# Residual plus relative-position attention gated by a top-1 mixture of experts

A Trainium2 kernel in Tile, and a series of changes to it. Each change is traced through the code, then its result is given.

The kernel normalises the tokens, routes each to one expert, projects Q, K and V into DRAM, and runs the experts on gathered rows. Attention then walks 128 query chunks of 128 rows under `tc.manual_schedule()`: each iteration `n` has a few steps, and each step emits score matmuls into five `sp` PSUM slots, their drains, a list of small tasks, and some `far_values` matmuls bounded by a column credit. Near keys (`band`) take relative-position scores that are skewed through `qr_d`, while far keys use exponentials kept in `ex` tiles. Each unit of four chunks ends in `close_values` and four `finish` stages, which normalise, project, gate and store. The first pass shifts by the band maximum only; `flag` repeats the attention with the full maximum if any sum reaches `GREATEST`.

## The inputs

The reference program's inputs, by name, type and shape:

~~~text
L0_attn_x: float32 [2, 2048, 256]
L0_attn_Wq: float32 [256, 256]
L0_attn_bq: float32 [256]
L0_attn_Wk: float32 [256, 256]
L0_attn_bk: float32 [256]
L0_attn_Wv: float32 [256, 256]
L0_attn_bv: float32 [256]
L0_attn_Wo: float32 [256, 256]
L0_attn_bo: float32 [256]
L0_attn_rel_k: float32 [257, 16]
L0_attn_rel_v: float32 [257, 16]
L0_ffn_W1: float32 [8, 256, 1024]
L0_ffn_W2: float32 [8, 1024, 256]
L0_ffn_Wg: float32 [256, 8]
L0_ffn_bg: float32 [8]
~~~

## The kernel

This version passes the check below.

~~~python
from contextlib import ExitStack
import concourse.bass as bass
import concourse.tile as tile
from concourse import mybir
from concourse._compat import with_exitstack
from concourse.masks import make_identity
F32 = mybir.dt.float32
I32 = mybir.dt.int32
AF = mybir.ActivationFunctionType
ALU = mybir.AluOpType
AX = mybir.AxisListType
PSUM = bass.MemoryType.PSUM
DRAM = bass.MemoryType.DRAM
P = 128
HEADS = 16
HD = 16
HG = 4
NG = HEADS // HG
ONE = 30
RIGHT = 31
SUM = 16
MASS = 17
VW = MASS + 1
LOW = -3.0e38
GREATEST = 1e20
EPS = 1e-5
TB = 512
TE = 256
@with_exitstack
def attn_moe_gate_kernel(
    ctx: ExitStack,
    tc: tile.TileContext,
    x: bass.AP,
    wq: bass.AP,
    wk: bass.AP,
    wv: bass.AP,
    wo: bass.AP,
    bq: bass.AP,
    bk: bass.AP,
    bv: bass.AP,
    bo: bass.AP,
    relk: bass.AP,
    relk_cols: bass.AP,
    ones_rows: bass.AP,
    relv: bass.AP,
    relv_ends: bass.AP,
    relv_cols: bass.AP,
    w1: bass.AP,
    w2: bass.AP,
    wg: bass.AP,
    bg: bass.AP,
    out: bass.AP,
):
    nc = tc.nc
    B, S, D = x.shape
    T = B * S
    E, _, H = w1.shape
    ND, NH, NT = D // P, H // P, T // P
    NC, NQ = S // P, S // TB
    CB = TB // P
    xf = x.flatten_outer_dims()
    of = out.flatten_outer_dims()
    const = ctx.enter_context(tc.tile_pool(name="const", bufs=1))
    dram = ctx.enter_context(tc.tile_pool(name="dram", bufs=1, space=DRAM))
    ident = const.tile([P, P], F32, name="ident")
    make_identity(nc, ident)
    eps_t = const.tile([P, 1], F32, name="eps_t")
    nc.vector.memset(eps_t, EPS)
    wg_t = const.tile([P, ND, E], F32, name="wg_t")
    nc.sync.dma_start(out=wg_t, in_=wg.rearrange("(k p) e -> p k e", p=P))
    bg_t = const.tile([P, E], F32, name="bg_t")
    nc.sync.dma_start(out=bg_t, in_=bg.partition_broadcast(P))
    rank = const.tile([P, E], F32, name="rank")
    for e in range(E):
        nc.vector.memset(rank[:, e : e + 1], float(E - e))
    def load(name, shape, src):
        t = const.tile(shape, F32, name=name)
        nc.gpsimd.dma_start(out=t, in_=src)
        return t
    wq_t = load("wq_t", [P, ND, D], wq.rearrange("(k p) m -> p k m", p=P))
    wk_t = load("wk_t", [P, ND, D], wk.rearrange("(k p) m -> p k m", p=P))
    wv_t = load("wv_t", [P, ND, D], wv.rearrange("(k p) m -> p k m", p=P))
    bq_t = load("bq_t", [P, ND], bq)
    bk_t = load("bk_t", [P, ND], bk)
    bvl = load("bvl", [P, HEADS, HD], bv.partition_broadcast(P))
    rkc = load("rkc", [P, 2], relk_cols)
    rve = load("rve", [P, 2, HD], relv_ends.partition_broadcast(P))
    NE = T // TE + E - 1
    AE = TE // P
    gate_d = dram.tile([P, NT * D], F32, name="gate_d")
    xs_d = dram.tile([NE * TE, D], F32, name="xs_d")
    ys_d = dram.tile([NE * TE, D], F32, name="ys_d")
    q_d = dram.tile([D, T], F32, name="q_d")
    qx_d = dram.tile([2 * HEADS, T], F32, name="qx_d")
    k_d = dram.tile([D, T], F32, name="k_d")
    v_d = dram.tile([B * NG * P, NC * HG * VW], F32, name="v_d")
    slot = const.tile([P, NT], I32, name="slot")
    expert = const.tile([P, NE], I32, name="expert")
    with (
        tc.tile_pool(name="ln", bufs=6) as lnp,
        tc.tile_pool(name="ln1", bufs=1) as ln1,
        tc.tile_pool(name="proj", bufs=2) as prp,
        tc.tile_pool(name="lnps", bufs=3, space=PSUM) as lnps,
        tc.tile_pool(name="lgps", bufs=1, space=PSUM) as lgps,
        tc.tile_pool(name="pps", bufs=4, space=PSUM) as pps,
    ):
        xnT = ln1.tile([P, ND, T], F32, name="xnT")
        xn = ln1.tile([P, NT, D], F32, name="xn")
        plog = lgps.tile([P, NT, E], F32, name="plog")
        for i in range(T // TB):
            xt = lnp.tile([P, CB, D], F32, name="xt")
            nc.sync.dma_start(
                out=xt, in_=xf[i * TB : (i + 1) * TB, :].rearrange("(c p) d -> p c d", p=P)
            )
            st = lnp.tile([P, CB, 6], F32, name="st")
            mv = lnp.tile([P, CB, 2], F32, name="mv")
            for c in range(CB):
                nc.vector.bn_stats(out=st[:, c, :], in_=xt[:, c, :])
                nc.vector.bn_aggr(out=mv[:, c, :], in_=st[:, c, :])
            sd = lnp.tile([P, CB], F32, name="sd")
            nc.scalar.activation(sd, mv[:, :, 1], AF.Sqrt, bias=eps_t)
            rs = lnp.tile([P, CB], F32, name="rs")
            nc.vector.reciprocal(rs, sd)
            for c in range(CB):
                nc.vector.tensor_scalar(
                    xn[:, i * CB + c, :],
                    xt[:, c, :],
                    mv[:, c, 0:1],
                    rs[:, c : c + 1],
                    ALU.subtract,
                    ALU.mult,
                )
            for k in range(ND):
                ps = lnps.tile([P, CB, P], F32, name="tps")
                for c in range(CB):
                    nc.tensor.transpose(ps[:, c, :], xn[:, i * CB + c, k * P : (k + 1) * P], ident)
                nc.scalar.copy(
                    xnT[:, k, i * TB : (i + 1) * TB], ps.rearrange("p c q -> p (c q)")
                )
            for c in range(CB):
                t = i * CB + c
                for k in range(ND):
                    nc.tensor.matmul(
                        plog[:, t, :],
                        lhsT=xnT[:, k, t * P : (t + 1) * P],
                        rhs=wg_t[:, k, :],
                        start=(k == 0),
                        stop=(k == ND - 1),
                    )
        zrow = ln1.tile([P, 2, D], F32, name="zrow")
        nc.gpsimd.memset(zrow, 0.0)
        for i in range(NE * TE // (2 * P)):
            nc.sync.dma_start(
                out=xs_d[i * 2 * P : (i + 1) * 2 * P, :].rearrange("(a p) d -> p a d", p=P), in_=zrow
            )
        lg = ln1.tile([P, NT, E], F32, name="lg")
        nc.vector.tensor_tensor(
            lg, plog, bg_t.unsqueeze(1).to_broadcast([P, NT, E]), ALU.add
        )
        top = ln1.tile([P, NT, 1], F32, name="top")
        nc.vector.tensor_reduce(top, lg, AX.X, ALU.max)
        key = ln1.tile([P, NT, E], F32, name="key")
        nc.vector.tensor_tensor(key, lg, top.to_broadcast([P, NT, E]), ALU.is_equal)
        nc.vector.tensor_tensor(
            key, key, rank.unsqueeze(1).to_broadcast([P, NT, E]), ALU.mult
        )
        top2 = ln1.tile([P, NT, 1], F32, name="top2")
        nc.vector.tensor_reduce(top2, key, AX.X, ALU.max)
        onehot = ln1.tile([P, NT, E], F32, name="onehot")
        nc.vector.tensor_tensor(onehot, key, top2.to_broadcast([P, NT, E]), ALU.is_equal)
        before = ln1.tile([P, P], F32, name="before")
        nc.gpsimd.memset(before, 1.0)
        nc.gpsimd.affine_select(
            out=before, in_=before, compare_op=ALU.is_ge, fill=0.0, base=-1,
            pattern=[[1, P]], channel_multiplier=-1,
        )
        ones = ln1.tile([P, P], F32, name="ones")
        nc.gpsimd.memset(ones, 1.0)
        flat = onehot.rearrange("p t e -> p (t e)")
        pr = lnps.tile([P, NT, E], F32, name="tps")
        nc.tensor.matmul(pr.rearrange("p t e -> p (t e)"), lhsT=before, rhs=flat, start=True, stop=True)
        pt = lnps.tile([P, NT, E], F32, name="tps")
        nc.tensor.matmul(pt.rearrange("p t e -> p (t e)"), lhsT=ones, rhs=flat, start=True, stop=True)
        tot = ln1.tile([P, NT, E], F32, name="tot")
        nc.vector.tensor_copy(tot, pt)
        run = tot
        step = 1
        while step < NT:
            nxt = ln1.tile([P, NT, E], F32, name=f"run{step}")
            nc.vector.tensor_copy(nxt[:, :step, :], run[:, :step, :])
            nc.vector.tensor_tensor(nxt[:, step:, :], run[:, step:, :], run[:, : NT - step, :], ALU.add)
            run, step = nxt, step * 2
        ni = ln1.tile([P, E], I32, name="ni")
        nc.vector.tensor_scalar(ni, run[:, NT - 1, :], float(TE - 1), None, ALU.add)
        bits = TE.bit_length() - 1
        nc.vector.tensor_scalar(ni, ni, bits, bits, ALU.arith_shift_right, ALU.logical_shift_left)
        ends = ln1.tile([P, E], F32, name="ends")
        nc.vector.tensor_copy(ends, ni)
        first = ln1.tile([P, E], F32, name="first")
        nc.vector.memset(first[:, 0:1], 0.0)
        for e in range(1, E):
            nc.vector.tensor_copy(first[:, e : e + 1], ends[:, e - 1 : e])
            nc.vector.tensor_tensor(
                ends[:, e : e + 1], ends[:, e : e + 1], ends[:, e - 1 : e], ALU.add
            )
        at = ln1.tile([P, NT, E], F32, name="at")
        nc.vector.tensor_tensor(at, run, tot, ALU.subtract)
        nc.vector.tensor_tensor(at, pr, at, ALU.add)
        nc.vector.tensor_tensor(at, at, first.unsqueeze(1).to_broadcast([P, NT, E]), ALU.add)
        nc.vector.tensor_tensor(at, at, onehot, ALU.mult)
        slotf = ln1.tile([P, NT, 1], F32, name="slotf")
        nc.vector.tensor_reduce(slotf, at, AX.X, ALU.add)
        nc.vector.tensor_copy(slot, slotf[:, :, 0])
        begin = ln1.tile([P, NE], F32, name="begin")
        nc.gpsimd.iota(
            begin, pattern=[[TE, NE]], base=0, channel_multiplier=0,
            allow_small_or_imprecise_dtypes=True,
        )
        over = ln1.tile([P, NE, E], F32, name="over")
        nc.vector.tensor_tensor(
            over,
            ends.unsqueeze(1).to_broadcast([P, NE, E]),
            begin.unsqueeze(2).to_broadcast([P, NE, E]),
            ALU.is_le,
        )
        expf = ln1.tile([P, NE, 1], F32, name="expf")
        nc.vector.tensor_reduce(expf, over, AX.X, ALU.add)
        nc.vector.tensor_scalar(expert, expf[:, :, 0], float(E - 1), None, ALU.min)
        scattered = []
        for t in range(NT):
            put = nc.gpsimd.indirect_dma_start(
                out=xs_d,
                out_offset=bass.IndirectOffsetOnAxis(ap=slot[:, t : t + 1], axis=0),
                in_=xn[:, t, :],
                in_offset=None,
            ).ins
            if scattered:
                tc.declare_no_dep(put, scattered[-1], reason="slots differ")
            scattered.append(put)
        nc.vector.tensor_scalar(bq_t, bq_t, HD**-0.5, None, ALU.mult)
        nc.vector.tensor_scalar(bk_t, bk_t, rkc[:, 0:1], None, ALU.add)
        nc.vector.tensor_tensor(
            bvl, bvl, rve[:, 0:1, :].to_broadcast([P, HEADS, HD]), ALU.add
        )
        right = ln1.tile([P, HEADS], F32, name="right")
        nc.vector.tensor_tensor(
            right, rkc[:, 1:2].to_broadcast([P, HEADS]), rkc[:, 0:1].to_broadcast([P, HEADS]),
            ALU.subtract,
        )
        rights = []
        for a in range(ND):
            r = ln1.tile([P, HEADS], F32, name=f"right{a}")
            nc.gpsimd.affine_select(
                out=r, in_=right, compare_op=ALU.is_ge, fill=0.0, base=a * P,
                pattern=[[-HD, HEADS]], channel_multiplier=1,
            )
            nc.gpsimd.affine_select(
                out=r, in_=r, compare_op=ALU.is_ge, fill=0.0, base=HD - 1 - a * P,
                pattern=[[HD, HEADS]], channel_multiplier=-1,
            )
            rights.append(r)
        zq = ln1.tile([HEADS, TB], F32, name="zq")
        nc.gpsimd.memset(zq, 0.0)
        qx_heads = qx_d.rearrange("(h two) t -> h two t", two=2)
        vts = []
        for n in range(2):
            vt = ln1.tile([P, CB, HEADS, VW], F32, name=f"vt{n}")
            nc.gpsimd.memset(vt, 1.0)
            vts.append(vt)
        for i in range(T // TB):
            cols = slice(i * TB, (i + 1) * TB)
            def project(w, a, bias, scale, dst, name):
                ps = pps.tile([P, TB], F32, name="pp")
                for k in range(ND):
                    nc.tensor.matmul(
                        ps,
                        lhsT=w[:, k, a * P : (a + 1) * P],
                        rhs=xnT[:, k, cols],
                        start=(k == 0),
                        stop=(k == ND - 1),
                    )
                t = prp.tile([P, TB], F32, name=name)
                nc.scalar.activation(t, ps, AF.Identity, bias=bias[:, a : a + 1], scale=scale)
                nc.sync.dma_start(out=dst[a * P : (a + 1) * P, cols], in_=t)
                return t
            qs = [project(wq_t, a, bq_t, HD**-0.5, q_d, f"q{a}") for a in range(ND)]
            ps = pps.tile([HEADS, TB], F32, name="pp")
            for a in range(ND):
                nc.tensor.matmul(ps, lhsT=rights[a], rhs=qs[a], start=(a == 0), stop=(a == ND - 1))
            rt = prp.tile([HEADS, TB], F32, name="rt")
            nc.scalar.copy(rt, ps)
            nc.sync.dma_start(out=qx_heads[:, 1, cols], in_=rt)
            nc.sync.dma_start(out=qx_heads[:, 0, cols], in_=zq)
            for a in range(ND):
                project(wk_t, a, bk_t, 1.0, k_d, f"k{a}")
            vt = vts[i % 2]
            for half in range(2):
                ps = pps.tile([P, 2, HEADS, HD], F32, name="pp")
                for c in range(2):
                    t0 = i * TB + (2 * half + c) * P
                    for k in range(ND):
                        nc.tensor.matmul(
                            ps[:, c, :, :],
                            lhsT=xnT[:, k, t0 : t0 + P],
                            rhs=wv_t[:, k, :],
                            start=(k == 0),
                            stop=(k == ND - 1),
                        )
                nc.vector.tensor_tensor(
                    vt[:, 2 * half : 2 * half + 2, :, :HD],
                    ps,
                    bvl.unsqueeze(1).to_broadcast([P, 2, HEADS, HD]),
                    ALU.add,
                )
            b, c0 = divmod(i * CB, NC)
            for g in range(NG):
                G = b * NG + g
                nc.sync.dma_start(
                    out=v_d[G * P : (G + 1) * P, c0 * HG * VW : (c0 + CB) * HG * VW].rearrange(
                        "p (c j x) -> p c j x", c=CB, j=HG
                    ),
                    in_=vt[:, :, g * HG : (g + 1) * HG, :],
                )
    wo_t = load("wo_t", [P, NG, D], wo.rearrange("(g p) m -> p g m", p=P))
    bo_t = load("bo_t", [P, D], bo.partition_broadcast(P))
    relk_t = load("relk_t", [P, TB], relk)
    rvd = load("rvd", [P, 2, HD], relv.rearrange("(a p) d -> p a d", p=P))
    rvc = load("rvc", [P, 2], relv_cols)
    ones_r = load("ones_r", [P, 1], ones_rows)
    vdiff = const.tile([P, 1], F32, name="vdiff")
    nc.vector.tensor_tensor(vdiff, rvc[:, 1:2], rvc[:, 0:1], ALU.subtract)
    with (
        tc.tile_pool(name="setup", bufs=1) as sup,
        tc.tile_pool(name="setupps", bufs=2, space=PSUM) as supps,
    ):
        into = sup.tile([P, HG, 32], F32, name="into")
        nc.gpsimd.memset(into, 0.0)
        for j in range(HG):
            nc.vector.tensor_copy(
                into[32 * j : 32 * j + 32, j, MASS : MASS + 1], vdiff[32 * j : 32 * j + 32, :]
            )
        for g in range(NG):
            ps = supps.tile([P, D], F32, name="so")
            nc.tensor.matmul(
                ps, lhsT=into.rearrange("p j i -> p (j i)"), rhs=wo_t[:, g, :], start=True, stop=True
            )
            nc.vector.tensor_tensor(wo_t[:, g, :], ps, wo_t[:, g, :], ALU.add)
    rel0 = const.tile([P, 1], F32, name="rel0")
    nc.vector.tensor_copy(rel0, relk_t[:, 0:1])
    nc.vector.tensor_scalar(relk_t, relk_t, rel0, None, ALU.subtract)
    nc.vector.tensor_tensor(rvd, rvd, rve[:, 0:1, :].to_broadcast([P, 2, HD]), ALU.subtract)
    q_homes, k_homes = [], []
    for n in range(3):
        t = const.tile([P, TB], F32, name=f"q{n}")
        nc.gpsimd.memset(t, 0.0)
        q_homes.append(t)
    for n in range(2):
        t = const.tile([P, S], F32, name=f"kT{n}")
        nc.vector.tensor_copy(t, ones_r.to_broadcast([P, S]))
        k_homes.append(t)
    NCH = B * NG * NC
    NU = NCH // CB
    stat = const.tile([P, NCH, HG, 2], F32, name="stat")
    nc.gpsimd.memset(stat, LOW)
    recs = const.tile([P, NU, CB, HG], F32, name="recs")
    zeros = const.tile([P, HG, P], F32, name="zeros")
    nc.gpsimd.memset(zeros, 0.0)
    mass = const.tile([P, 32], F32, name="mass")
    nc.gpsimd.memset(mass, 0.0)
    nc.gpsimd.memset(mass[:, MASS : MASS + 1], 1.0)
    shifts = []
    for n in range(2 * CB):
        z = const.tile([P, HG, 32], F32, name=f"shift{n}")
        nc.gpsimd.memset(z, 0.0)
        shifts.append(z)
    qr_d = []
    for n in range(3):
        z = dram.tile([P, HG * TB], F32, name=f"qr_d{n}")
        nc.sync.dma_start(out=z.rearrange("p (j r) -> p j r", r=TB)[:, :, :P], in_=zeros)
        qr_d.append(z)
    after = mybir.DependencyInfo(mybir.DependencyClass.Sync, mybir.DependencyReason.DATA)
    with (
        tc.tile_pool(name="wexp", bufs=2) as wep,
        tc.tile_pool(name="hid", bufs=2) as hidp,
        tc.tile_pool(name="xps", bufs=2, space=PSUM) as xps,
        tc.tile_pool(name="hps", bufs=4, space=PSUM) as hps,
        tc.tile_pool(name="yps", bufs=2, space=PSUM) as yps,
    ):
        for i in range(NE):
            e = nc.sync.value_load(expert[0:1, i : i + 1], min_val=0, max_val=E - 1)
            w1_t = wep.tile([P, ND, H], F32, name="w1_t")
            nc.sync.dma_start(
                out=w1_t, in_=w1[bass.ds(e, 1), :, :].rearrange("o (k p) h -> p (o k) h", p=P)
            )
            w2_t = wep.tile([P, NH, D], F32, name="w2_t")
            nc.sync.dma_start(
                out=w2_t, in_=w2[bass.ds(e, 1), :, :].rearrange("o (k p) d -> p (o k) d", p=P)
            )
            rows_i = slice(i * TE, (i + 1) * TE)
            xs = hidp.tile([P, AE, D], F32, name="xs")
            get = nc.scalar.dma_start(
                out=xs, in_=xs_d[rows_i, :].rearrange("(a p) d -> p a d", p=P)
            ).ins
            for put in scattered:
                tc.add_manual_dep(get, put.name, after, reason="xs_d")
            ps = xps.tile([P, ND, TE], F32, name="xp")
            for k in range(ND):
                for a in range(AE):
                    nc.tensor.transpose(
                        ps[:, k, a * P : (a + 1) * P], xs[:, a, k * P : (k + 1) * P], ident
                    )
            xsT = hidp.tile([P, ND, TE], F32, name="xsT")
            nc.vector.tensor_copy(xsT, ps)
            hT = hidp.tile([P, NH, TE], F32, name="hT")
            for h in range(0, NH, 2):
                ps = hps.tile([P, 2, TE], F32, name="hp")
                for n in range(2):
                    for k in range(ND):
                        nc.tensor.matmul(
                            ps[:, n, :],
                            lhsT=w1_t[:, k, (h + n) * P : (h + n + 1) * P],
                            rhs=xsT[:, k, :],
                            start=(k == 0),
                            stop=(k == ND - 1),
                        )
                nc.scalar.activation(hT[:, h : h + 2, :], ps, AF.Gelu_apprx_tanh)
            yp = yps.tile([P, AE, D], F32, name="yp")
            for a in range(AE):
                for h in range(NH):
                    nc.tensor.matmul(
                        yp[:, a, :],
                        lhsT=hT[:, h, a * P : (a + 1) * P],
                        rhs=w2_t[:, h, :],
                        start=(h == 0),
                        stop=(h == NH - 1),
                    )
            ys = hidp.tile([P, AE, D], F32, name="ys")
            nc.vector.tensor_copy(ys, yp)
            nc.scalar.dma_start(out=ys_d[rows_i, :].rearrange("(a p) d -> p a d", p=P), in_=ys)
    def chunk(c):
        return slice(c * P, (c + 1) * P)
    def attention(again):
        with ExitStack() as own:
            _attention(own, again)
    def _attention(own, again):
        accp = own.enter_context(tc.tile_pool(name="sacc", bufs=1))
        gop = own.enter_context(tc.tile_pool(name="gout", bufs=2))
        kvp = own.enter_context(tc.tile_pool(name="kv", bufs=2))
        qrp = own.enter_context(tc.tile_pool(name="qr", bufs=1))
        rp = own.enter_context(tc.tile_pool(name="r", bufs=3))
        bandp = own.enter_context(tc.tile_pool(name="band", bufs=2))
        wrtp = own.enter_context(tc.tile_pool(name="wrt", bufs=1))
        smp = own.enter_context(tc.tile_pool(name="small", bufs=2))
        exps = own.enter_context(tc.tile_pool(name="exps", bufs=18))
        finp = own.enter_context(tc.tile_pool(name="fin", bufs=2))
        outp = own.enter_context(tc.tile_pool(name="outp", bufs=1))
        scr = own.enter_context(tc.tile_pool(name="scr", bufs=3, space=DRAM))
        sps = own.enter_context(tc.tile_pool(name="sps", bufs=5, space=PSUM))
        avps = own.enter_context(tc.tile_pool(name="avps", bufs=1, space=PSUM))
        mps = own.enter_context(tc.tile_pool(name="mps", bufs=2, space=PSUM))
        own.enter_context(tc.manual_schedule())
        groups, units, chunks, accs = {}, {}, {}, {}
        def load_q(U):
            G, u = divmod(U, NQ)
            b, g = divmod(G, NG)
            q = q_homes[U % 3]
            t0 = b * S + u * TB
            for j in range(HG):
                h = g * HG + j
                nc.sync.dma_start(
                    out=q[32 * j : 32 * j + HD, :], in_=q_d[h * HD : (h + 1) * HD, t0 : t0 + TB]
                )
                nc.sync.dma_start(
                    out=q[32 * j + ONE : 32 * j + 32, :], in_=qx_d[2 * h : 2 * h + 2, t0 : t0 + TB]
                )
            units[U] = {"G": G, "c0": u * CB, "q": q}
        def load_kv(G):
            b, g = divmod(G, NG)
            kT = k_homes[G % 2]
            for j in range(HG):
                h = g * HG + j
                nc.sync.dma_start(
                    out=kT[32 * j : 32 * j + HD, :],
                    in_=k_d[h * HD : (h + 1) * HD, b * S : (b + 1) * S],
                )
            v = kvp.tile([P, NC, HG, VW], F32, name="v")
            nc.sync.dma_start(out=v.rearrange("p c j x -> p (c j x)"), in_=v_d[G * P : (G + 1) * P, :])
            groups[G] = {"kT": kT, "v": v}
        gates = {}
        def gate(i, stage):
            if stage == 0:
                yt = gates[i] = gop.tile([P, CB * D], F32, name="yt")
                for c in range(CB):
                    t = i * CB + c
                    nc.gpsimd.indirect_dma_start(
                        out=yt[:, c * D : (c + 1) * D],
                        out_offset=None,
                        in_=ys_d,
                        in_offset=bass.IndirectOffsetOnAxis(ap=slot[:, t : t + 1], axis=0),
                    )
                return
            yt = gates.pop(i)
            gt = gop.tile([P, CB * D], F32, name="gt2")
            nc.scalar.activation(gt, yt, AF.Tanh, scale=0.5)
            nc.gpsimd.tensor_scalar(gt, gt, 0.5, 0.5, ALU.mult, ALU.add)
            nc.gpsimd.tensor_tensor(gt, gt, yt, ALU.mult)
            nc.sync.dma_start(out=gate_d[:, i * CB * D : (i + 1) * CB * D], in_=gt)
        def chunk_of(n):
            if n not in chunks:
                un = units[n // CB]
                c = un["c0"] + n % CB
                lo, hi = max(c - 1, 0), min(c + 2, NC)
                far = [(a, True) for a in range(lo)] + [(a, False) for a in range(hi, NC)]
                chunks[n] = {
                    "un": un, "gr": groups[un["G"]], "c": c, "i": n % CB, "lo": lo, "hi": hi,
                    "f0": lo - c + 1, "f1": hi - c + 1, "far": far,
                }
            return chunks[n]
        def off_band(n):
            ch = chunk_of(n)
            q, kT, i = ch["un"]["q"], ch["gr"]["kT"], ch["i"]
            banks = -(-len(ch["far"]) // CB)
            most = smp.tile([P, HG, CB], F32, name="most")
            for s in range(banks):
                keys = ch["far"][s * CB : (s + 1) * CB]
                for j in range(HG):
                    ps = sps.tile([P, TB], F32, name="sp")
                    to = 0
                    for left in (True, False):
                        these = [a for a, side in keys if side == left]
                        if these:
                            rows, w = RIGHT if left else RIGHT + 1, len(these) * P
                            nc.tensor.matmul(
                                ps[:, to : to + w],
                                lhsT=q[32 * j : 32 * j + rows, chunk(i)],
                                rhs=kT[32 * j : 32 * j + rows, these[0] * P : these[0] * P + w],
                                start=True,
                                stop=True,
                            )
                            to += w
                    nc.vector.tensor_reduce(most[:, j, s : s + 1], ps[:, :to], AX.X, ALU.max)
            nc.vector.tensor_reduce(stat[:, n, :, 1:2], most[:, :, :banks], AX.X, ALU.max)
        def rel_scores(n, j):
            ch = chunk_of(n)
            if "qr" not in ch:
                ch["qr"] = qrp.tile([P, HG, 3 * P], F32, name="qr")
                ch["qrs"] = 0
            ps = sps.tile([P, TB], F32, name="sp")
            nc.tensor.matmul(
                ps[:, : 3 * P],
                lhsT=ch["un"]["q"][32 * j : 32 * j + 32, chunk(ch["i"])],
                rhs=relk_t[32 * j : 32 * j + 32, P:],
                start=True,
                stop=True,
            )
            def drain():
                nc.vector.tensor_copy(ch["qr"][:, j, :], ps[:, : 3 * P])
                ch["qrs"] += 1
                if ch["qrs"] < HG:
                    return
                d = qr_d[n % 3]
                nc.sync.dma_start(
                    out=d.rearrange("p (j r) -> p j r", r=TB)[:, :, P:], in_=ch["qr"]
                )
                ch["r"] = rp.tile([P, HG, 3 * P], F32, name="r")
                nc.sync.dma_start(
                    out=ch["r"],
                    in_=bass.AP(
                        d.tensor, d.offset + P - 1, [[HG * TB - 1, P], [TB, HG], [1, 3 * P]]
                    ),
                )
            return drain
        def band_scores(n, j):
            ch = chunk_of(n)
            f0, f1 = ch["f0"], ch["f1"]
            bw = (f1 - f0) * P
            ps = sps.tile([P, TB], F32, name="sp")
            nc.tensor.matmul(
                ps[:, :bw],
                lhsT=ch["un"]["q"][32 * j : 32 * j + RIGHT, chunk(ch["i"])],
                rhs=ch["gr"]["kT"][32 * j : 32 * j + RIGHT, ch["lo"] * P : ch["lo"] * P + bw],
                start=True,
                stop=True,
            )
            def drain():
                r = ch["r"][:, j, f0 * P : f1 * P]
                nc.vector.tensor_tensor_reduce(
                    out=r,
                    in0=ps[:, :bw],
                    in1=r,
                    scale=1.0,
                    scalar=LOW,
                    op0=ALU.add,
                    op1=ALU.max,
                    accum_out=stat[:, n, j, 0:1],
                )
                ch["raw"] = ch.get("raw", 0) + 1
                if ch["raw"] == HG:
                    nc.vector.tensor_reduce(
                        shifts[n % (2 * CB)][:, :, ONE : ONE + 1], stat[:, n, :, :], AX.X, ALU.max,
                        negate=True,
                    )
            return drain
        def band_weights(n, heads):
            ch = chunk_of(n)
            r, f0, f1 = ch["r"], ch["f0"], ch["f1"]
            for j in heads:
                nc.scalar.activation(
                    r[:, j, f0 * P : f1 * P],
                    r[:, j, f0 * P : f1 * P],
                    AF.Exp,
                    bias=shifts[n % (2 * CB)][:, j, ONE : ONE + 1],
                )
            if j < HG - 1:
                return
            if f0 > 0:
                nc.gpsimd.memset(r[:, :, : f0 * P], 0.0)
            if f1 < 3:
                nc.gpsimd.memset(r[:, :, f1 * P :], 0.0)
            d = scr.tile([P, HG * 3 * P], F32, name="w_d")
            nc.gpsimd.dma_start(out=d, in_=r.rearrange("p j k -> p (j k)"))
            ch["wr"] = bandp.tile([P, HG, 2 * P], F32, name="wr")
            nc.gpsimd.dma_start(
                out=ch["wr"],
                in_=bass.AP(d.tensor, d.offset, [[HG * 3 * P + 1, P], [3 * P, HG], [1, 2 * P]]),
            )
        def put_shifts(U):
            ps = mps.tile([P, TB], F32, name="mp")
            for i in range(CB):
                z = shifts[(U * CB + i) % (2 * CB)]
                nc.tensor.transpose(ps[:, chunk(i)], z.rearrange("p j i -> p (j i)"), ident)
            q = units[U]["q"]
            nc.vector.tensor_tensor(q, ps, q, ALU.add)
        def turn_band(n, part):
            ch = chunk_of(n)
            f0, f1 = ch["f0"], ch["f1"]
            nf = f1 - f0
            if part >= nf:
                return
            if part == 0:
                ch["wt"] = bandp.tile([P, HG * 3, P], F32, name="wt")
            ps = mps.tile([P, HG, P], F32, name="mp")
            for x in range(HG):
                j, f = divmod(part * HG + x, nf)
                nc.tensor.transpose(ps[:, x, :], ch["r"][:, j, chunk(f0 + f)], ident)
            dst = ch["wt"][:, part * HG : (part + 1) * HG, :]
            if part == 1:
                nc.scalar.copy(dst, ps)
            else:
                nc.vector.tensor_copy(dst, ps)
            if part == nf - 1 and f1 == 3:
                ch["wm"] = bandp.tile([P, HG, P], F32, name="wm")
                nc.gpsimd.affine_select(
                    out=ch["wm"],
                    in_=ch["wt"][:, : HG * nf, :].rearrange("p (j f) q -> p j f q", f=nf)[:, :, nf - 1, :],
                    compare_op=ALU.is_ge,
                    fill=0.0,
                    base=0,
                    pattern=[[0, HG], [-1, P]],
                    channel_multiplier=1,
                )
        def turn_rel(n, pair):
            ch = chunk_of(n)
            if pair == 0:
                ch["wrt"] = wrtp.tile([P, HG, 2, P], F32, name="wrt")
            ps = mps.tile([P, 2, 2, P], F32, name="mp")
            for jj in range(2):
                for a in range(2):
                    nc.tensor.transpose(ps[:, jj, a, :], ch["wr"][:, 2 * pair + jj, chunk(a)], ident)
            dst = ch["wrt"][:, 2 * pair : 2 * pair + 2, :, :]
            if pair == 0:
                nc.scalar.copy(dst, ps)
            else:
                nc.vector.tensor_copy(dst, ps)
        def band_values(n):
            ch = chunk_of(n)
            un, v, c, f0, f1 = ch["un"], ch["gr"]["v"], ch["c"], ch["f0"], ch["f1"]
            nf = f1 - f0
            if ch["i"] == 0:
                un["band"] = bandp.tile([P, TB], F32, name="band")
            ps = mps.tile([P, P], F32, name="mp")
            def add(lhsT, rhs, start=False, stop=False):
                for j in range(HG):
                    w = lhsT(j)
                    nc.tensor.matmul(
                        ps[32 * j : 32 * j + w.shape[-1], :], lhsT=w, rhs=rhs(j), start=start,
                        stop=stop, skip_group_check=True,
                    )
            wm = ch["wm"] if f1 == 3 else zeros
            add(lambda j: mass, lambda j: wm[:, j, :], start=True)
            for f in range(f0, f1):
                add(
                    lambda j: v[:, c - 1 + f, j, :MASS],
                    lambda j: ch["wt"][:, j * nf + f - f0, :],
                )
            for a in range(2):
                add(lambda j: rvd[:, a, :], lambda j: ch["wrt"][:, j, a, :], stop=(a == 1))
            nc.scalar.copy(un["band"][:, chunk(ch["i"])], ps)
            del chunks[n]
        def far_tiles(U):
            c0 = units[U]["c0"]
            tiles = [[(kc, 0, TB, RIGHT, 0)] for kc in range(0, c0 - 1)]
            tiles += [[(kc, 0, TB, RIGHT + 1, 0)] for kc in range(c0 + CB + 1, NC)]
            for pair in (((-1, 1, CB), (1, 3, CB)), ((0, 2, CB), (3, 0, 2)), ((4, 0, 3), (2, 0, 1))):
                t, at = [], 0
                for dk, a, e in pair:
                    if 0 <= c0 + dk < NC:
                        t.append((c0 + dk, a * P, e * P, RIGHT if e == CB else RIGHT + 1, at))
                        at += (e - a) * P
                if t:
                    tiles.append(t)
            return tiles
        def far_scores(U, tile_, j, exs):
            un = units[U]
            q, kT = un["q"], groups[un["G"]]["kT"]
            n = sum(e - a for _, a, e, _, _ in tile_)
            ps = sps.tile([P, TB], F32, name="sp")
            for kc, a, e, rows, at in tile_:
                nc.tensor.matmul(
                    ps[:, at : at + e - a],
                    lhsT=kT[32 * j : 32 * j + rows, chunk(kc)],
                    rhs=q[32 * j : 32 * j + rows, a:e],
                    start=True,
                    stop=True,
                )
            def drain():
                exs[j] = exps.tile([P, TB], F32, name="ex")
                nc.scalar.activation(exs[j][:, :n], ps[:, :n], AF.Exp)
            return drain
        def far_values(U, piece, exs):
            un = units[U]
            v = groups[un["G"]]["v"]
            kc, a, e, rows, at = piece
            cols = MASS if rows == RIGHT else VW
            for j in range(HG):
                nc.tensor.matmul(
                    un["av"][32 * j : 32 * j + cols, a:e],
                    lhsT=v[:, kc, j, :cols],
                    rhs=exs[j][:, at : at + e - a],
                    start=False,
                    stop=False,
                    skip_group_check=True,
                )
        def open_values(U):
            units[U]["av"] = avps.tile([P, TB], F32, name="av")
            nc.vector.memset(units[U]["av"], 0.0)
        def close_values(U):
            un = units[U]
            un["o"] = finp.tile([P, TB], F32, name="o")
            nc.vector.tensor_tensor(un["o"], un["av"], un["band"], ALU.add)
        def finish(U, stage):
            un = units[U]
            o, c0 = un["o"], un["c0"]
            b, g = divmod(un["G"], NG)
            if stage == 0:
                ps = mps.tile([P, CB, HG, 32], F32, name="mp")
                for i in range(CB):
                    nc.tensor.transpose(
                        ps[:, i, :, :].rearrange("p j i -> p (j i)"), o[:, chunk(i)], ident
                    )
                nc.vector.reciprocal(recs[:, U, :, :], ps[:, :, :, SUM])
                un["rec"] = smp.tile([P, CB, HG, 32], F32, name="recw")
                nc.gpsimd.tensor_copy(
                    un["rec"], recs[:, U, :, :].unsqueeze(3).to_broadcast([P, CB, HG, 32])
                )
                return
            if stage == 1:
                ps = mps.tile([P, TB], F32, name="mp")
                for i in range(CB):
                    nc.tensor.transpose(
                        ps[:, chunk(i)], un["rec"][:, i, :, :].rearrange("p j i -> p (j i)"), ident
                    )
                nc.vector.tensor_tensor(o, ps, o, ALU.mult)
                return
            i = 2 * (stage - 2)
            c = c0 + i
            if g == 0 and c == 0:
                accs[b] = accp.tile([P, NC, D], F32, name="sacc")
            ps = mps.tile([P, 2, D], F32, name="mp")
            for n in range(2):
                nc.tensor.matmul(
                    ps[:, n, :], lhsT=o[:, chunk(i + n)], rhs=wo_t[:, g, :], start=True, stop=True
                )
            sc = accs[b][:, c : c + 2, :]
            if g == 0:
                nc.vector.tensor_tensor(sc, ps, bo_t.unsqueeze(1).to_broadcast([P, 2, D]), ALU.add)
                return
            nc.vector.tensor_tensor(sc, ps, sc, ALU.add)
            if g < NG - 1:
                return
            t0 = b * NC + c
            src = slice(t0 * P, (t0 + 2) * P)
            gt = outp.tile([P, 2, D], F32, name="gt")
            nc.sync.dma_start(
                out=gt.rearrange("p c d -> p (c d)"), in_=gate_d[:, t0 * D : (t0 + 2) * D]
            )
            xt = outp.tile([P, 2, D], F32, name="xo")
            nc.sync.dma_start(out=xt, in_=xf[src, :].rearrange("(c p) d -> p c d", p=P))
            nc.gpsimd.tensor_tensor(gt, gt, sc, ALU.mult)
            nc.gpsimd.tensor_tensor(xt, xt, gt, ALU.add)
            nc.sync.dma_start(out=of[src, :].rearrange("(c p) d -> p c d", p=P), in_=xt)
        if again:
            for n in range(NCH):
                if n % NC == 0:
                    load_kv(n // NC)
                if n % CB == 0:
                    load_q(n // CB)
                off_band(n)
            chunks.clear()
        load_q(0)
        load_kv(0)
        for drain in [rel_scores(0, j) for j in range(HG)]:
            drain()
        values = []
        queues = [[] for _ in range(HG)]
        credit, step = 0, 0
        open_values(0)
        def halves(tile_):
            for kc, a, e, rows, at in tile_:
                w = min(e - a, 2 * P)
                for x in range(0, e - a, w):
                    yield kc, a + x, min(a + x + w, e), rows, at + x
        def give_values(share):
            nonlocal credit
            credit = min(credit + share, 8 * P)
            while values and values[0][3] <= step and 2 * credit >= values[0][1][2] - values[0][1][1]:
                U, piece, exs, _, last = values.pop(0)
                far_values(U, piece, exs)
                credit -= piece[2] - piece[1]
                if last:
                    close_values(U)
                    if U + 1 < NU:
                        open_values(U + 1)
                    if values:
                        values[0][3] = max(values[0][3], step + 1)
        n = 0
        while n < NCH or values or any(queues) or n <= NCH + 2 * CB + 1:
            U, i = divmod(n, CB)
            G, m = divmod(n, NC)
            live = n < NCH
            if i == 0 and 0 < U <= NU:
                tiles = far_tiles(U - 1)
                for t in tiles:
                    exs = {}
                    for j in range(HG):
                        queues[j].append((U - 1, t, exs, step + 2, t is tiles[-1]))
                even = [len(tiles) * (x + 1) // CB - len(tiles) * x // CB for x in range(CB)]
            if not live:
                steps = max(5, max(len(x) for x in queues)) if n >= NCH + CB else 5
            else:
                steps = 2 + (even[i] if U > 0 else 3)
            rel_at, band_at = (0, 0, 1, 2), tuple(steps - 3 + x for x in (0, 1, 2, 2))
            small = {}
            def at(k, what, *args):
                small.setdefault(k, []).append((what, args))
            if i == 0 and 0 < U <= NU:
                at(0, put_shifts, U - 1)
            if live and i == 1 and U + 1 < NU:
                at(2, load_q, U + 1)
            if live and m == 6 and (G + 1) * NC < NCH:
                at(0, load_kv, G + 1)
            if not again:
                if 2 <= n < 2 + T // TB:
                    at(3, gate, n - 2, 0)
                if 4 <= n < 4 + T // TB:
                    at(2, gate, n - 4, 1)
            if 0 <= n - 3 < NCH:
                at(1, band_values, n - 3)
            if 0 <= n - 2 < NCH:
                at(0, turn_band, n - 2, 2)
                at(4, turn_rel, n - 2, 0)
                at(4, turn_rel, n - 2, 1)
            if 0 <= n - 1 < NCH:
                for k, heads in ((0, (0,)), (1, (1, 2)), (2, (3,))):
                    at(k, band_weights, n - 1, heads)
                for part in range(2):
                    at(2, turn_band, n - 1, part)
            Uf, stage = divmod(n - 2, CB)
            if 0 <= Uf - 2 < NU:
                at(0, finish, Uf - 2, stage)
            for k in range(steps):
                drains, filled = [], []
                for j in range(HG):
                    if n + 1 < NCH and k == rel_at[j]:
                        filled.append((1, j, rel_scores, (n + 1, j), None))
                    elif live and k == band_at[j]:
                        filled.append((1, j, band_scores, (n, j), None))
                    elif queues[j] and queues[j][0][3] <= step:
                        Uv, t, exs, _, last = queues[j].pop(0)
                        filled.append((0, j, far_scores, (Uv, t, j, exs), last))
                mine = [x for x in filled if x[0] == 0]
                other = [x for x in filled if x[0] == 1]
                filled = []
                while mine or other:
                    filled += mine[:1] + other[:1]
                    mine, other = mine[1:], other[1:]
                drains = [what(*args) for _, _, what, args, _ in filled]
                for drain in drains:
                    drain()
                for what, args in small.get(k, []):
                    what(*args)
                if not live:
                    give_values(5 * P)
                elif k % 2:
                    give_values((5 if k == 1 else 7) * P)
                step += 1
                for kind, j, _, args, last in filled:
                    if kind == 0 and len(args[3]) == HG and not args[3].get("given"):
                        Uv, t, _, exs = args
                        exs["given"] = True
                        pieces = list(halves(t))
                        for x, piece in enumerate(pieces):
                            values.append([Uv, piece, exs, step, last and x == len(pieces) - 1])
            n += 1
    attention(False)
    with (
        tc.tile_pool(name="flag", bufs=1) as fp,
        tc.tile_pool(name="flagps", bufs=1, space=PSUM) as fps,
    ):
        ok = fp.tile([P, NU * CB * HG], F32, name="ok")
        nc.vector.reciprocal(ok, recs.rearrange("p u c j -> p (u c j)"))
        nc.vector.tensor_scalar(ok, ok, 10.0 * GREATEST, GREATEST, ALU.min, ALU.is_lt)
        least = fp.tile([P, 1], F32, name="least")
        nc.vector.tensor_reduce(least, ok, AX.X, ALU.min)
        every = fp.tile([P, P], F32, name="every")
        nc.gpsimd.memset(every, 1.0)
        ps = fps.tile([P, 1], F32, name="count")
        nc.tensor.matmul(ps, lhsT=every, rhs=least, start=True, stop=True)
        flag = const.tile([P, 1], I32, name="flag")
        nc.vector.tensor_scalar(flag, ps, -1.0, float(P), ALU.mult, ALU.add)
    again = nc.values_load(flag[0:1, 0:1], min_val=0, max_val=P)
    with tc.If(again > 0):
        attention(True)
def _heads(w):
    import numpy as np
    wide = np.zeros((*w.shape[:-1], HEADS, 32), w.dtype)
    wide[..., :HD] = w.reshape(*w.shape[:-1], HEADS, HD)
    return wide
def _layout(i):
    import numpy as np
    a = {k[3:]: np.asarray(v) for k, v in i.items()}
    D = a["attn_x"].shape[-1]
    ones_rows = np.zeros((HG, 32), a["attn_bk"].dtype)
    ones_rows[:, [ONE, RIGHT]] = 1.0
    rk, rv = a["attn_rel_k"], a["attn_rel_v"]
    ext = np.concatenate([np.repeat(rk[:1], P, 0), rk[1:], np.repeat(rk[-1:], P, 0)], 0)
    relk = np.zeros((HG, 32, ext.shape[0]), rk.dtype)
    relk[:, :HD, :] = ext.T
    cols = np.zeros((HG, 32, 2), rv.dtype)
    cols[:, :HD, :] = rv[[0, -1]].T
    return {
        "x": a["attn_x"],
        "wq": a["attn_Wq"].T,
        "wk": a["attn_Wk"].T,
        "wv": a["attn_Wv"].T,
        "wo": _heads(a["attn_Wo"]).reshape(D, HEADS * 32).T,
        "bq": a["attn_bq"].reshape(-1, P).T,
        "bk": a["attn_bk"].reshape(-1, P).T,
        "bv": a["attn_bv"].reshape(HEADS, HD),
        "bo": a["attn_bo"],
        "relk": relk.reshape(P, -1),
        "relk_cols": np.tile(rk[[0, -1]].T, (P // HD, 1)),
        "ones_rows": ones_rows.reshape(P, 1),
        "relv": rv[:-1],
        "relv_ends": rv[[0, -1]],
        "relv_cols": cols.reshape(P, 2),
        "w1": a["ffn_W1"],
        "w2": a["ffn_W2"],
        "wg": a["ffn_Wg"],
        "bg": a["ffn_bg"],
    }
def kernel(**inputs):
    import numpy as np
    import concourse.bacc as bacc
    from concourse.bass_utils import run_bass_kernel_spmd
    nc = bacc.Bacc("TRN2", target_bir_lowering=False, num_devices=1)
    arrays, args = {}, {}
    for name, a in _layout(inputs).items():
        a = np.ascontiguousarray(a)
        arrays[f"in_{name}_dram"] = a
        args[name] = nc.dram_tensor(
            f"in_{name}_dram", a.shape, mybir.dt.from_np(a.dtype), kind="ExternalInput"
        ).ap()
    args["out"] = nc.dram_tensor("out_0_dram", args["x"].shape, F32, kind="ExternalOutput").ap()
    with tile.TileContext(nc) as tc:
        attn_moe_gate_kernel(tc, **args)
    r = run_bass_kernel_spmd(nc, [arrays], core_ids=[0])
    return r.results[0]["out_0_dram"]
~~~

## The check

Each version is built for the chip and then run in the instruction-level simulator with its race detector on. The run must end, and the outputs must be finite and agree with the reference within bounds. A version can fail by a data race (a PSUM bank conflict among them), a semaphore race, a deadlock, NaN or inf, wrong values, a read of memory that it has not written, or a refusal by the build. The simulator fills memory that was never written with NaN and refuses most reads of bytes that still belong to an earlier tile. Tile gives a tile its slot at its first write; tiles of one tag take their slots in the order in which the code first writes them, while other ready work may be reordered; a deadlock over slots is found when the kernel is built.

## Change 1, to the kernel above

~~~diff
--- before.py
+++ after.py
@@ -543,33 +543,37 @@
         def rel_scores(n, j):
             ch = chunk_of(n)
             if "qr" not in ch:
-                ch["qr"] = qrp.tile([P, HG, 3 * P], F32, name="qr")
-                ch["qrs"] = 0
+                ch["qr"] = qrp.tile([P, 2, HG, 3 * P], F32, name="qr")
+                chunk_of(n + 1)["qr"] = ch["qr"]
             ps = sps.tile([P, TB], F32, name="sp")
-            nc.tensor.matmul(
-                ps[:, : 3 * P],
-                lhsT=ch["un"]["q"][32 * j : 32 * j + 32, chunk(ch["i"])],
-                rhs=relk_t[32 * j : 32 * j + 32, P:],
-                start=True,
-                stop=True,
-            )
+            for x in range(2):
+                nc.tensor.matmul(
+                    ps[:, 2 * x * P : 2 * (x + 1) * P],
+                    lhsT=ch["un"]["q"][32 * j : 32 * j + 32, chunk(ch["i"] + x)],
+                    rhs=relk_t[32 * j : 32 * j + 32, P : 3 * P],
+                    start=True,
+                    stop=True,
+                )
             def drain():
-                nc.vector.tensor_copy(ch["qr"][:, j, :], ps[:, : 3 * P])
-                ch["qrs"] += 1
-                if ch["qrs"] < HG:
-                    return
-                d = qr_d[n % 3]
-                nc.sync.dma_start(
-                    out=d.rearrange("p (j r) -> p j r", r=TB)[:, :, P:], in_=ch["qr"]
-                )
-                ch["r"] = rp.tile([P, HG, 3 * P], F32, name="r")
-                nc.sync.dma_start(
-                    out=ch["r"],
-                    in_=bass.AP(
-                        d.tensor, d.offset + P - 1, [[HG * TB - 1, P], [TB, HG], [1, 3 * P]]
-                    ),
+                nc.vector.tensor_copy(
+                    ch["qr"][:, :, j, : 2 * P], ps.rearrange("p (x r) -> p x r", x=2)
                 )
             return drain
+        def to_keys(n):
+            ch = chunk_of(n)
+            qr = ch["qr"][:, n % 2, :, :]
+            nc.vector.tensor_copy(
+                qr[:, :, 2 * P :], qr[:, :, 2 * P - 1 : 2 * P].to_broadcast([P, HG, P])
+            )
+            d = qr_d[n % 3]
+            nc.sync.dma_start(out=d.rearrange("p (j r) -> p j r", r=TB)[:, :, P:], in_=qr)
+            ch["r"] = rp.tile([P, HG, 3 * P], F32, name="r")
+            nc.sync.dma_start(
+                out=ch["r"],
+                in_=bass.AP(
+                    d.tensor, d.offset + P - 1, [[HG * TB - 1, P], [TB, HG], [1, 3 * P]]
+                ),
+            )
         def band_scores(n, j):
             ch = chunk_of(n)
             f0, f1 = ch["f0"], ch["f1"]
@@ -644,10 +648,7 @@
                 j, f = divmod(part * HG + x, nf)
                 nc.tensor.transpose(ps[:, x, :], ch["r"][:, j, chunk(f0 + f)], ident)
             dst = ch["wt"][:, part * HG : (part + 1) * HG, :]
-            if part == 1:
-                nc.scalar.copy(dst, ps)
-            else:
-                nc.vector.tensor_copy(dst, ps)
+            nc.vector.tensor_copy(dst, ps)
             if part == nf - 1 and f1 == 3:
                 ch["wm"] = bandp.tile([P, HG, P], F32, name="wm")
                 nc.gpsimd.affine_select(
@@ -811,6 +812,7 @@
         load_kv(0)
         for drain in [rel_scores(0, j) for j in range(HG)]:
             drain()
+        to_keys(0)
         values = []
         queues = [[] for _ in range(HG)]
         credit, step = 0, 0
@@ -820,9 +822,9 @@
                 w = min(e - a, 2 * P)
                 for x in range(0, e - a, w):
                     yield kc, a + x, min(a + x + w, e), rows, at + x
-        def give_values(share):
+        def give_values(columns):
             nonlocal credit
-            credit = min(credit + share, 8 * P)
+            credit = min(credit + columns, 10 * P)
             while values and values[0][3] <= step and 2 * credit >= values[0][1][2] - values[0][1][1]:
                 U, piece, exs, _, last = values.pop(0)
                 far_values(U, piece, exs)
@@ -844,19 +846,20 @@
                     exs = {}
                     for j in range(HG):
                         queues[j].append((U - 1, t, exs, step + 2, t is tiles[-1]))
-                even = [len(tiles) * (x + 1) // CB - len(tiles) * x // CB for x in range(CB)]
+                share = (3, 4, 3, len(tiles) - 10)
             if not live:
                 steps = max(5, max(len(x) for x in queues)) if n >= NCH + CB else 5
             else:
-                steps = 2 + (even[i] if U > 0 else 3)
-            rel_at, band_at = (0, 0, 1, 2), tuple(steps - 3 + x for x in (0, 1, 2, 2))
+                steps = (2 - i % 2) + (share[i] if U > 0 else 3 + i % 2)
+            rel_at = (4, 1, 2, 3) if n % 2 == 0 and n + 2 < NCH else [None] * HG
+            band_at = range(steps - HG, steps)
             small = {}
             def at(k, what, *args):
                 small.setdefault(k, []).append((what, args))
             if i == 0 and 0 < U <= NU:
                 at(0, put_shifts, U - 1)
             if live and i == 1 and U + 1 < NU:
-                at(2, load_q, U + 1)
+                at(0, load_q, U + 1)
             if live and m == 6 and (G + 1) * NC < NCH:
                 at(0, load_kv, G + 1)
             if not again:
@@ -868,8 +871,10 @@
                 at(1, band_values, n - 3)
             if 0 <= n - 2 < NCH:
                 at(0, turn_band, n - 2, 2)
-                at(4, turn_rel, n - 2, 0)
-                at(4, turn_rel, n - 2, 1)
+                at(min(4, steps - 1), turn_rel, n - 2, 0)
+                at(min(4, steps - 1), turn_rel, n - 2, 1)
+            if n + 1 < NCH:
+                at(0, to_keys, n + 1)
             if 0 <= n - 1 < NCH:
                 for k, heads in ((0, (0,)), (1, (1, 2)), (2, (3,))):
                     at(k, band_weights, n - 1, heads)
@@ -881,8 +886,8 @@
             for k in range(steps):
                 drains, filled = [], []
                 for j in range(HG):
-                    if n + 1 < NCH and k == rel_at[j]:
-                        filled.append((1, j, rel_scores, (n + 1, j), None))
+                    if k == rel_at[j]:
+                        filled.append((1, j, rel_scores, (n + 2, j), None))
                     elif live and k == band_at[j]:
                         filled.append((1, j, band_scores, (n, j), None))
                     elif queues[j] and queues[j][0][3] <= step:
@@ -902,7 +907,7 @@
                 if not live:
                     give_values(5 * P)
                 elif k % 2:
-                    give_values((5 if k == 1 else 7) * P)
+                    give_values((6 if k == 1 else 8) * P)
                 step += 1
                 for kind, j, _, args, last in filled:
                     if kind == 0 and len(args[3]) == HG and not args[3].get("given"):
~~~

This change has rel_scores handle two chunks per call into a shared qr tile, moves the repeated columns and the skewing DMAs into to_keys, and reassigns step counts, head slots and value credits. Two things are to be checked: whether exps' eighteen slots cover the tiles that far_values has yet to read, and whether to_keys finishes with the single qr slot before the next pair's first write.

An `ex` tile takes its slot at its `Exp` and is free after its tile's last `far_values` piece. In live iterations `give_values` runs at k = 1 with 6P columns and at k = 3 with 8P, capped at 10P; a full tile costs 4P and frees four slots. From step 2 of a unit the heads write 2, 2, 2, 4 and 3 tiles, so 13 stand at k = 1 of i = 1, where two whole tiles are spent. The count meets 13 again in i = 3. At n = 126, where `rel_at` holds `None`, each head gains a far step, and the peak is 14 at n = 127, k = 3. Eighteen slots cover it.

For even n the first write to the pair n + 2 is head 1's drain at k = 1 of `rel_at = (4, 1, 2, 3)`. The old tile's last accesses, the edge copy and the DMA in `to_keys(n + 1)`, are emitted at k = 0; `to_keys(n)` came an iteration earlier. Even chunks have 2 + 3 = 5 steps, so all four drains precede `to_keys(n + 2)`. The single slot is always released first.

Verdict: it passes the check.

Result: the version passed the check.

## Change 2, on top of change 1

~~~diff
--- before.py
+++ after.py
@@ -668,11 +668,7 @@
             for jj in range(2):
                 for a in range(2):
                     nc.tensor.transpose(ps[:, jj, a, :], ch["wr"][:, 2 * pair + jj, chunk(a)], ident)
-            dst = ch["wrt"][:, 2 * pair : 2 * pair + 2, :, :]
-            if pair == 0:
-                nc.scalar.copy(dst, ps)
-            else:
-                nc.vector.tensor_copy(dst, ps)
+            nc.vector.tensor_copy(ch["wrt"][:, 2 * pair : 2 * pair + 2, :, :], ps)
         def band_values(n):
             ch = chunk_of(n)
             un, v, c, f0, f1 = ch["un"], ch["gr"]["v"], ch["c"], ch["f0"], ch["f1"]
@@ -696,7 +692,7 @@
                 )
             for a in range(2):
                 add(lambda j: rvd[:, a, :], lambda j: ch["wrt"][:, j, a, :], stop=(a == 1))
-            nc.scalar.copy(un["band"][:, chunk(ch["i"])], ps)
+            nc.vector.tensor_copy(un["band"][:, chunk(ch["i"])], ps)
             del chunks[n]
         def far_tiles(U):
             c0 = units[U]["c0"]
@@ -851,7 +847,7 @@
                 steps = max(5, max(len(x) for x in queues)) if n >= NCH + CB else 5
             else:
                 steps = (2 - i % 2) + (share[i] if U > 0 else 3 + i % 2)
-            rel_at = (4, 1, 2, 3) if n % 2 == 0 and n + 2 < NCH else [None] * HG
+            rel_at = range(HG) if n % 2 == 0 and n + 2 < NCH else [None] * HG
             band_at = range(steps - HG, steps)
             small = {}
             def at(k, what, *args):
@@ -874,7 +870,7 @@
                 at(min(4, steps - 1), turn_rel, n - 2, 0)
                 at(min(4, steps - 1), turn_rel, n - 2, 1)
             if n + 1 < NCH:
-                at(0, to_keys, n + 1)
+                at(1, to_keys, n + 1)
             if 0 <= n - 1 < NCH:
                 for k, heads in ((0, (0,)), (1, (1, 2)), (2, (3,))):
                     at(k, band_weights, n - 1, heads)
~~~

This change moves the turn_rel and band_values copies onto the vector engine, sets rel_at to range(HG), and issues to_keys one step later. Two things are to be checked: whether both chunks' to_keys calls on a qr tile precede the next pair's first write into qrp's one slot, and whether no head's rel_at step coincides with its band_at step.

`qrp` has one slot, held by pair 0: the prologue's `rel_scores(0, j)` filled it and `to_keys(0)` read its first half. At n = 0 `rel_at = range(HG)` emits `rel_scores(2, 0)` at k = 0, and its drain is the next `qr` tile's first write. `at(1, to_keys, n + 1)` puts `to_keys(1)`, the reader of the second half, at k = 1.

The drain's copy waits for the slot. The slot waits for `to_keys(1)`'s DMA, the DMA for that function's `tensor_copy`, and this copy stands behind the waiting drain: `tc.manual_schedule()` keeps the code's order, and the vector queue is strict FIFO by the Trainium skill's PSUM page. The tensor engine continues until rel 0, band 0, rel 1, band 1 and rel 2 fill the five `sps` slots, all awaiting vector drains; `band_scores(0, 2)` finds none.

The head steps do not collide. Even chunks have 2 + 3 = 5 steps, so `band_at` covers 1 to 4 and head j uses steps j and j + 1. The circle at `qr` remains.

Verdict: it deadlocks.

Result: the version deadlocked.

~~~text
DeadlockException: Deadlock detected!
Tile sp_2790 (needed by I-2791, InstMatmult from kernel.py::582) is waiting for a slot of tag 'sp' (without tag= or offset=, a tile's tag is its name) of pool 'sps' (bufs=5); all of that tag's slots are held by sp_2768, sp_2772, sp_2774, sp_2783, sp_2785.
Tile qr_2767 (needed by I-2771, InstTensorCopy from kernel.py::558) is waiting for a slot of tag 'qr' (without tag= or offset=, a tile's tag is its name) of pool 'qr' (bufs=1); all of that tag's slots are held by qr_2744.
If the tiles on a line above must be live at the same time, raise bufs= for their tag or give some of them another tag.
  line 986, in kernel: with tile.TileContext(nc) as tc:
~~~

## Change 3, to the kernel above

~~~diff
--- before.py
+++ after.py
@@ -834,7 +834,7 @@
                     if values:
                         values[0][3] = max(values[0][3], step + 1)
         n = 0
-        while n < NCH or values or any(queues) or n <= NCH + 2 * CB + 1:
+        while n < NCH or values or any(queues) or n <= NCH + 2 * CB:
             U, i = divmod(n, CB)
             G, m = divmod(n, NC)
             live = n < NCH
@@ -864,20 +864,18 @@
                     at(3, gate, n - 2, 0)
                 if 4 <= n < 4 + T // TB:
                     at(2, gate, n - 4, 1)
-            if 0 <= n - 3 < NCH:
-                at(1, band_values, n - 3)
             if 0 <= n - 2 < NCH:
-                at(0, turn_band, n - 2, 2)
-                at(4, turn_rel, n - 2, 0)
-                at(4, turn_rel, n - 2, 1)
+                at(0, turn_rel, n - 2, 0)
+                at(0, turn_rel, n - 2, 1)
+                at(3, band_values, n - 2)
             if 0 <= n - 1 < NCH:
                 for k, heads in ((0, (0,)), (1, (1, 2)), (2, (3,))):
                     at(k, band_weights, n - 1, heads)
-                for part in range(2):
-                    at(2, turn_band, n - 1, part)
-            Uf, stage = divmod(n - 2, CB)
+                for k, part in ((2, 0), (4, 1), (4, 2)):
+                    at(k, turn_band, n - 1, part)
+            Uf, stage = divmod(n - 1, CB)
             if 0 <= Uf - 2 < NU:
-                at(0, finish, Uf - 2, stage)
+                at(2 if stage else 4, finish, Uf - 2, stage)
             for k in range(steps):
                 drains, filled = [], []
                 for j in range(HG):
@@ -902,7 +900,7 @@
                 if not live:
                     give_values(5 * P)
                 elif k % 2:
-                    give_values((5 if k == 1 else 7) * P)
+                    give_values((5 if k == 3 else 7) * P)
                 step += 1
                 for kind, j, _, args, last in filled:
                     if kind == 0 and len(args[3]) == HG and not args[3].get("given"):
~~~

This change runs band_values one chunk earlier, shifts turn_rel, turn_band and finish to other steps, swaps the give_values shares and shortens the loop by one iteration. Two things are to be checked: whether close_values(U) has set un["o"] before finish(U, 0) reads it, and whether every bandp tile is first written only after the last read of its slot's previous tile is emitted.

`finish(U, 0)` follows from `divmod(n - 1, CB)` equal to (U + 2, 0): n = 4U + 9, k = 4. The 14 or 13 far tiles of U are queued at n = 4U + 4; with `even[i]` free steps per head and the two-step wait, the last is scored at k = 1 of n = 4U + 8. Shares of 7P at k = 1 and 5, and 5P at k = 3, leave only that tile pending, and the give at k = 3 has 8P for at most 4P. It calls `close_values(U)`, one chunk ahead. Units 30 and 31, given 5P every step from n = 128 on, close at n = 128 and 131. `finish(31, 3)` falls at n = 136 = NCH + 2 * CB, the loop's last trip.

Each `bandp` tag has two slots. For chunk c, `wr` lives from c + 1, k = 2 to c + 2, k = 0; `wt` from c + 1, k = 2 and `wm` from c + 1, k = 4, both until `band_values` at c + 2, k = 3. Chunk c + 2 writes none before c + 3. `band` starts at 4U + 2 and is read by 4U + 8, before U + 2 starts at 4U + 10.

Verdict: it passes the check.

Result: the version passed the check.
